# A change to a kernel

A Trainium2 kernel in Tile. Each change is traced through the code before it is run; then its result is given, and at the end why.

## The inputs

From the reference program:

~~~python
kernel_name = 'mk_hybrid_d1_jaxref_r4_6a0e86'
~~~

The reference program's inputs, by name, type and shape:

~~~text
L0_attn_a_x: float32 [4, 1024, 256]
L0_attn_a_w_qkv: float32 [768, 256]
L0_attn_a_w_gated: float32 [256, 256]
L0_attn_a_w_proj: float32 [256, 256]
L0_attn_a_gn_weight: float32 [256]
L0_attn_a_gn_bias: float32 [256]
L0_attn_b_time_maa_x: float32 [256]
L0_attn_b_time_maa_wkvrg: float32 [5, 256]
L0_attn_b_tm_w1: float32 [256, 160]
L0_attn_b_tm_w2: float32 [5, 32, 256]
L0_attn_b_time_decay: float32 [256]
L0_attn_b_td_w1: float32 [256, 64]
L0_attn_b_td_w2: float32 [64, 256]
L0_attn_b_time_faaaa: float32 [16, 16]
L0_attn_b_Wr: float32 [256, 256]
L0_attn_b_Wk: float32 [256, 256]
L0_attn_b_Wv: float32 [256, 256]
L0_attn_b_Wg: float32 [256, 256]
L0_attn_b_Wo: float32 [256, 256]
L0_attn_b_ln_w: float32 [256]
L0_attn_b_ln_b: float32 [256]
L0_ffn_Wg: float32 [8, 256]
L0_ffn_bg: float32 [8]
L0_ffn_w1: float32 [8, 512, 256]
L0_ffn_w2: float32 [8, 256, 256]
~~~

## The kernel

This version passes the check below. Parts that the changes do not touch are left out, as marked.

~~~python
from contextlib import ExitStack
import numpy as np
import concourse.bass as bass
import concourse.tile as tile
from concourse import mybir
from concourse.ap import dram_disjoint_views
from concourse._compat import with_exitstack
F32 = mybir.dt.float32
I32 = mybir.dt.int32
AF = mybir.ActivationFunctionType
ALU = mybir.AluOpType
AX = mybir.AxisListType
P = 128
B, T, C = 4, 1024, 256
KC = C // P
BLK = 512
NB = T // BLK
NT = BLK // P
H, D = 16, 16
GH = P // D
E = 8
DFF = 512
EPS = 1e-5
NEG = -3.0e38
GRP = 4
NBLK = B * NB
TT = NBLK * NT
NSL = 2 * TT + E - 1
HB = NBLK // 2
HT = HB * NT
FULL = 2 * HT - E + 1
W = C + 4
N_OUT = 2 * TT * P
O_ID = 0
O_KEY = O_ID + P
O_TRI = O_KEY + E
# ... lines 37 to 43 stand in the diff
O_CAUSAL = 0
O_GAMMA = O_CAUSAL + P
O_PAR = O_GAMMA + KC * P
N_RET = O_PAR + 2
N_AVG = P
O_SEL = 0
O_SUM = O_SEL + 4 * 32
N_CORE = O_SUM + P
O_CEN = 0
O_VAR = O_CEN + P
O_REP = O_VAR + KC * 32
N_TAIL = O_REP + KC * P
A_RET = N_KEEP
A_AVG = A_RET + N_RET
A_CORE = A_AVG + N_AVG
A_TAIL = A_CORE + N_CORE
A_PICK = A_TAIL + N_TAIL
N_CONST = A_PICK + 4 * P
V_GNW, V_GNB, V_MAAX, V_MAA, V_DECAY, V_U, V_LNW, V_LNB = 0, 1, 2, 3, 8, 9, 10, 11
N_VEC = 12
@with_exitstack
def hybrid_kernel(
    ctx: ExitStack,
    tc: tile.TileContext,
    x: bass.AP,
    rope: bass.AP,
    consts: bass.AP,
    vecs: bass.AP,
    w_qkv: bass.AP,
    w_gated: bass.AP,
# ... lines 74 to 88 left out
):
    nc = tc.nc
    mm = nc.tensor.matmul
    F = bass.MemoryType.PSUM
    def pool(name, side="left"):
        return tc.alloc_tile_pool(name=name, bufs=1, side=side, reuse_waits="tile")
    def banks(name):
        return tc.alloc_tile_pool(name=name, bufs=1, space=F, reuse_waits="tile")
    keep = pool("keep")
    small = tc.alloc_tile_pool(name="small", bufs=4)
    ps = banks("ps")
    def psum(shape, name, tag="mm"):
        t = ps.tile([P, 512], F32, name=name, tag=tag, bufs=3 if tag == "mm" else 1)
        n = int(np.prod(shape[1:]))
        if len(shape) == 2:
            return t[:, :n]
        return t[:, :n].rearrange("p (a b) -> p a b", b=shape[2])
    cst = keep.tile([P, N_KEEP], F32, name="cst")
    nc.sync.dma_start(out=cst, in_=consts[:, 0:N_KEEP])
    res = {}
    def load_x(b):
        for k in range(NB):
            r = keep.tile([P, NT, C], F32, name=f"res{b}_{k}", tag=f"res{b}_{k}")
            nc.sync.dma_start(
                out=r, in_=x[b, k * BLK : (k + 1) * BLK, :].rearrange("(i p) c -> p i c", p=P)
            )
            res[b * NB + k] = r
    load_x(0)
    vec = keep.tile([P, KC, N_VEC], F32, name="vec")
    nc.sync.dma_start(out=vec, in_=vecs.rearrange("p (k n) -> p k n", k=KC))
    ident = cst[:, O_ID : O_ID + P]
    key = cst[:, O_KEY : O_KEY + E]
# ... lines 121 to 127 stand in the diff
    mhalf = keep.tile([P, NT], F32, name="mhalf")
    nc.gpsimd.memset(mhalf, -0.5)
    eps = keep.tile([P, 1], F32, name="eps")
    nc.gpsimd.memset(eps, EPS)
    def weight(src, name, where):
        n = src.shape[1]
        t = where.tile([P, KC, n], F32, name=name)
        nc.sync.dma_start(out=t, in_=src.rearrange("(k p) n -> p k n", p=P))
        return t
    def inv_sqrt(o, var, n, name, scale=1.0):
        t = small.tile([P, n], F32, name=name, tag=f"var{n}", bufs=2)
        nc.gpsimd.tensor_scalar(t, var, scale, EPS, ALU.mult, ALU.add)
        nc.gpsimd.tensor_tensor(o, t, mhalf[:, :n], ALU.pow)
    def stats_of(r, rstd, shift, who):
        mv = small.tile([P, NT, 2], F32, name=f"{who}mv", tag="mv")
        for i in range(NT):
            st = small.tile([P, 6], F32, name=f"{who}st", tag="st")
            nc.vector.bn_stats(st, r[:, i, :])
            nc.vector.bn_aggr(mv[:, i, :], st)
        inv_sqrt(rstd, mv[:, :, 1], NT, f"{who}ve")
        nc.gpsimd.tensor_scalar(shift, mv[:, :, 0], -1.0, None, ALU.mult)
        nc.gpsimd.tensor_tensor(shift, shift, rstd, ALU.mult)
    def across(xn, n, out, who):
        tp = psum([P, 2 * KC, P], f"{who}xtp").rearrange("p (i k) t -> p i k t", k=KC)
        for i in range(2):
            for k in range(KC):
                nc.tensor.transpose(tp[:, i, k, :], xn(2 * n + i)[:, k * P : (k + 1) * P], ident)
        nc.scalar.copy(out.rearrange("p k (i t) -> p i k t", i=2), tp)
    def project_part(zT, w, i, who):
        op = psum([P, 2, C], f"{who}op")
# ... lines 158 to 164 left out
    def retention(pt, pa, wide, wqkv, wgate, wproj):
        CH = T // P
# ... lines 167 to 171 left out
        slots = []
        for n in range(3):
            t = pa.tile([P, H, 2 * D], F32, name=f"a_vz{n}")
            nc.gpsimd.memset(t, 0.0)
            slots.append(t)
        def normed(bk):
            r = res[bk]
            rstd = small.tile([P, NT], F32, name="a_rstd", tag="rstd")
            shift = small.tile([P, NT], F32, name="a_shift", tag="shift")
            stats_of(r, rstd, shift, "a_")
            xn = pa.tile([P, NT, C], F32, name="a_xn", tag="a_xn", bufs=1)
            for i in range(NT):
                nc.vector.tensor_scalar(
                    xn[:, i, :], r[:, i, :], rstd[:, i : i + 1], shift[:, i : i + 1],
# ... lines 186 to 200 left out
        def table(i):
# ... lines 202 to 253 left out
        def results(i):
# ... lines 255 to 287 left out
        def spread_in(b):
            st = small.tile([P, KC, NB, 6], F32, name="a_stats", tag="a_stats", bufs=2)
            mv = small.tile([P, KC, 2], F32, name="a_gmv", tag="a_gmv", bufs=2)
            for g in range(KC):
                for k in range(NB):
# ... lines 293 to 307 left out
        def scale_of(b):
# ... lines 309 to 313 left out
            rstd = small.tile([P, KC], F32, name="a_rs", tag="a_rs", bufs=2)
            inv_sqrt(rstd, var, KC, "a_gve")
            scale = small.tile([P, KC], F32, name="a_scale", tag="a_scale", bufs=2)
            nc.vector.tensor_mul(scale, rstd, vec[:, :, V_GNW])
            shift = small.tile([P, KC], F32, name="a_shift", tag="a_shift", bufs=2)
            nc.vector.tensor_mul(shift, mean, scale)
            nc.vector.tensor_sub(shift, vec[:, :, V_GNB], shift)
            for k in range(NB):
                bk = b * NB + k
                for g in range(KC):
                    yn = pt.tile([P, BLK], F32, name="a_yn", tag="a_yn", bufs=2)
                    nc.scalar.activation(
                        yn, yT[b][:, g, k * BLK : (k + 1) * BLK], AF.Identity,
                        scale=scale[:, g : g + 1], bias=shift[:, g : g + 1],
                    )
                    nc.gpsimd.tensor_mul(gT[bk][:, g, :], yn, gT[bk][:, g, :])
        def plan(step, f, *a):
            fill[max(step, 0)].append((f, a))
        for bk in range(1, NBLK):
            for n in range(2):
                plan(bk * NT - 4 + n, turned, bk, n)
        for bk in range(NBLK):
            for m in range(KC):
                plan(bk * NT + 1 + m, gate, bk, m)
        for b in range(B):
            end = (b + 1) * CH
            plan(end, mean_of, b)
            plan(end + 1, scale_of, b)
            for k in range(NB):
                for i in range(0, NT, 2):
                    plan(end + 3 + k * NT // 2 + i // 2, lambda bk, i: add_part(
                        project_part(gT[bk], wproj, i, "a_"), res[bk], i), b * NB + k, i)
        def begin():
            table(0)
            table(1)
# ... lines 349 to 354 left out
            turn(0)
        def rest(i):
            for f, a in fill[i]:
                f(*a)
        def step(i):
            if i + 2 < N:
                table(i + 2)
            scores(i)
            if i + 1 < N:
                turn(i + 1)
            if i + 2 < N:
                products(i + 2)
            rest(i)
            if i % NT == 0 and i // NT + 2 < NBLK:
                normed(i // NT + 2)
            results(i)
            if i % CH == CH - 1:
                spread_in(i // CH)
        return begin, step, rest
    class Piece:
        def __init__(self, moe, start, blocks, prev=None):
            self.moe, self.start, self.prev = moe, start, prev
            self.apart = prev is None and moe.layer == 1
            self.nt = blocks * NT
        def sm(self, shape, name, dt=F32, bufs=1):
            t = ph.tile([P, int(np.prod(shape))], dt, name=name, tag=name, bufs=bufs)
            shape = [self.nt if n == HT else n for n in shape]
            t = t[:, : int(np.prod(shape))]
            return t if len(shape) == 1 else t.rearrange("p (a b) -> p a b", b=shape[1])
# ... lines 384 to 391 stand in the diff
            nc.scalar.activation(
                xn, res[self.start + i // NT][:, i % NT, :], AF.Identity,
                scale=self.rstd[:, i : i + 1], bias=self.shift[:, i : i + 1],
            )
        def tokens(self, n):
            xn = self.xn = [ph.tile([P, C], F32, name="m_xn", tag="m_xn", bufs=4) for i in range(NT)]
            for i in range(NT):
                self.normed(xn[i], n * NT + i)
        def turned(self):
            tT = self.tT = ph.tile([P, KC, BLK], F32, name="m_tT", tag="m_tT", bufs=1)
            for m in range(2):
                across(lambda i: self.xn[i], m, tT[:, :, 2 * m * P : (2 * m + 2) * P], "m_")
        def logits(self, n):
            self.tokens(n)
            self.turned()
            self.product()
        def product(self):
            tT = self.tT
            lp = self.lp = psum([P, NT, E], "m_lp")
            for i in range(NT):
                for c in range(KC):
                    mm(lp[:, i, :], lhsT=tT[:, c, i * P : (i + 1) * P], rhs=wr[:, c, :],
                       start=(c == 0), stop=(c == KC - 1))
        def biased(self, n):
            nc.vector.tensor_add(
                self.logit[:, n * NT : (n + 1) * NT, :], self.lp,
                bias.unsqueeze(1).to_broadcast([P, NT, E]),
            )
        def route(self):
# ... lines 421 to 426 left out
        def tmp(self, shape, name):
            if not self.apart:
                return self.sm(shape, name)
            n = int(np.prod(shape))
# ... lines 431 to 433 left out
        def routing(self):
            sm, tmp, logit, nt = self.sm, self.tmp, self.logit, self.nt
            def wide(t):
                return t.unsqueeze(2).to_broadcast([P, nt, E])
            def per(t, n=nt):
                return t.unsqueeze(1).to_broadcast([P, n, E])
            def each(t, n=nt):
                return t.unsqueeze(2).to_broadcast([P, E, n])
            if self.apart:
                self.bank("m_choice")
            tops, hots, wheres = [], [], []
            cur = logit
            eq = tmp([HT, E], "m_eq")
            for n in range(2):
                top = (tmp, sm)[n]([HT], f"m_top{n}")
                nc.vector.tensor_reduce(top, cur, AX.X, ALU.max)
                nc.vector.tensor_tensor(eq, cur, wide(top), ALU.is_equal)
                nc.vector.tensor_mul(eq, eq, per(key))
                where = sm([HT], f"m_where{n}")
                nc.vector.tensor_reduce(where, eq, AX.X, ALU.max)
                hot = (tmp, sm)[n]([HT, E], f"m_hot{n}")
                nc.vector.tensor_tensor(hot, eq, wide(where), ALU.is_equal)
                if n == 0:
                    cur = tmp([HT, E], "m_rest")
                    nc.vector.scalar_tensor_tensor(cur, hot, NEG, logit, ALU.mult, ALU.add)
                tops.append(top)
                wheres.append(where)
                hots.append(hot)
                if n == 0:
                    yield
            both = sm([HT, E], "m_both")
# ... lines 465 to 471 stand in the diff
            nc.scalar.activation(ex, dif, AF.Exp)
            if self.apart:
                hot = sm([HT, E], "m_hot0")
                nc.scalar.copy(hot, hots[0])
                hots[0] = hot
            yield
            both = both.rearrange("p i e -> p e i")
            rp = psum([P, 512], "m_rank")
            self.room, self.col = rp, 2 * nt * E
            rank, cnt = (rp[:, n * nt * E : (n + 1) * nt * E].rearrange(
                "p (e i) -> p e i", e=E) for n in range(2))
            mm(rank, lhsT=before, rhs=both, start=True, stop=True)
            mm(cnt, lhsT=every, rhs=both, start=True, stop=True)
            nc.vector.tensor_copy(tag[:, :, 2], dest[:, self.start * NT : self.start * NT + nt])
            yield
            if self.apart:
                each_cnt = sm([E, HT], "m_cnt")
                nc.scalar.copy(each_cnt, cnt)
            else:
                each_cnt = cnt
            run = tmp([E, HT], "m_run")
            nc.vector.tensor_tensor_scan(
                run.rearrange("p e i -> p (e i)"), chains[nt], cnt.rearrange("p e i -> p (e i)"),
                0.0, ALU.mult, ALU.add,
            )
            den = tmp([HT], "m_den")
            nc.vector.tensor_scalar_add(den, ex, 1.0)
            nc.vector.reciprocal(tag[:, :, 0], den)
            nc.vector.scalar_tensor_tensor(
                tag[:, :, 1], den, -2.0, tag[:, :, 0], ALU.add, ALU.mult)
            def pages(t, total, n, op=ALU.is_gt, first=0):
                more = (ph if n == HT else px).tile([P, E, n], F32, name="m_more", tag=f"m_more{n}")
                nc.vector.tensor_tensor(
                    more, each(total, n), steps[:, first : first + n].unsqueeze(1).to_broadcast(
# ... lines 506 to 508 left out
            def firsts(name, count, start):
                behind = sm([E], f"{name}_behind")
                nc.vector.tensor_tensor_scan(behind, every[:, 0:E], count, start, ALU.mult, ALU.add)
                t = sm([E], name)
                nc.vector.tensor_sub(t, behind, count)
                return t, behind[:, E - 1 : E]
            def begins(name, first, cap):
                t = sm([E], name)
                nc.vector.scalar_tensor_tensor(t, first, float(P), cap, ALU.mult, ALU.subtract)
                return t
            prev, last = self.prev, run[:, :, nt - 1]
            part, rise, low = tmp([E], "m_part"), tmp([E], "m_rise"), tmp([E], "m_low")
            cap = sm([E], "m_cap")
            if prev is None:
                self.order = 0
                full = pages(tmp([E], "m_whole"), last, HT, ALU.is_ge, 1)
                self.pages = pages(sm([E], "m_pages0"), last, HT)
# ... lines 526 to 532 left out
                self.counts = sm([E], "m_counts0")
# ... lines 534 to 537 left out
            else:
                k = self.order = prev.order + 1
                self.counts = sm([E], f"m_counts{k}")
                nc.vector.tensor_add(self.counts, prev.counts, last)
                self.pages = pages(sm([E], f"m_pages{k}"), self.counts, TT)
                nc.vector.tensor_sub(part, self.pages, prev.pages)
                f, self.used = firsts(f"m_first{k + 1}", part, prev.used)
                self.segments = prev.segments + [f]
                nc.vector.tensor_scalar_mul(cap, prev.pages, float(P))
                high = begins("m_high", f, cap)
                nc.vector.tensor_sub(rise, high, prev.open)
                nc.vector.tensor_add(cap, cap, prev.open)
                nc.vector.tensor_add(low, prev.open, prev.counts)
                self.open = sm([E], f"m_open{k}")
                nc.vector.scalar_tensor_tensor(
                    self.open, part, 0.0, rise, ALU.is_gt, ALU.mult)
                nc.vector.tensor_add(self.open, self.open, prev.open)
            if not self.apart:
                yield
            off = sm([E, HT], "m_off")
            nc.vector.tensor_sub(off, run, each_cnt)
            nc.vector.tensor_add(off, off, each(low))
            slot = cnt if self.apart else sm([E, HT], "m_eq")
            nc.vector.tensor_add(slot, rank, off)
            new = sm([E, HT], "m_rest")
            nc.vector.tensor_tensor(new, slot, each(cap), ALU.is_ge)
            nc.vector.tensor_mul(new, new, each(rise))
            nc.vector.tensor_add(slot, slot, new)
            if not self.apart:
                yield
            self.at = []
            for n in range(2):
                t = sm([HT, E], "m_rest")
# ... lines 571 to 577 stand in the diff
            moe = self.moe
            lo, n = (0, FULL) if self.prev is None else (FULL, NSL - FULL)
            where = ph if lo == 0 else px
            at = number[:, lo : lo + n]
            if k == 0:
                moe.expert_of = where.tile([P, n], F32, name="m_of", tag=f"m_of{lo}")
            of, f = moe.expert_of, self.segments[k]
            reach = where.tile([P, n, E - 1], F32, name="m_reach", tag=f"m_reach{lo}")
            nc.vector.tensor_tensor(
                reach, at.unsqueeze(2).to_broadcast([P, n, E - 1]),
                f[:, 1:E].unsqueeze(1).to_broadcast([P, n, E - 1]), ALU.is_ge)
            if k == 0:
                nc.vector.tensor_reduce(of, reach, AX.X, ALU.add)
            else:
                more = px.tile([P, n], F32, name="m_ofs", tag="m_ofs")
                nc.vector.tensor_reduce(more, reach, AX.X, ALU.add)
                nc.vector.tensor_add(of, of, more)
                nc.vector.tensor_scalar(more, at, f[:, 0:1], -float(E - 1), ALU.is_ge, ALU.mult)
                nc.vector.tensor_add(of, of, more)
            if k == 0 and lo == 0 or self.start + self.nt // NT == NBLK and k == self.order + 1:
                ofi = where.tile([P, n], I32, name="m_ofi", tag=f"m_ofi{lo}")
                nc.vector.tensor_copy(ofi, of)
                for j in range(n):
                    moe.ofi[lo + j] = ofi[0:1, j : j + 1]
                moe.ofs.append((lo, of))
        def send(self, i):
            row = ph.tile([P, W], F32, name="m_row", tag="m_row", bufs=6)
            self.normed(row[:, 0:C], i)
            nc.scalar.copy(row[:, C:W], self.tag[:, i, :])
            for n in range(2):
                nc.gpsimd.indirect_dma_start(
                    out=self.moe.sends[2 * (self.start * NT + i) + n][:, :],
                    out_offset=bass.IndirectOffsetOnAxis(ap=self.at[n][:, i : i + 1], axis=0),
# ... lines 611 to 617 stand in the diff
            self.slots = tc.dram_tile([NSL * P, W], F32, name=f"xg_all{layer}")
# ... lines 619 to 627 stand in the diff
            self.group = {lo + i: (g, i) for g, (lo, n) in enumerate(self.groups) for i in range(n)}
        def get(self, g):
            lo, n = self.groups[g]
            src = self.early if g > 1 and lo < FULL else self.slots
            t = self.xg[g] = px.tile([P, GRP, W], F32, name="m_xg", tag="m_xg", bufs=2)
            nc.sync.dma_start(
                out=t[:, 0:n, :],
                in_=src[lo * P : (lo + n) * P, :].rearrange("(j p) c -> p j c", p=P),
            )
        def fetch(self, j):
            g, i = self.group[j]
            if i == 0:
                self.get(g)
            tp = px2.tile([P, KC, P], F32, name="m_xtp", tag="m_xtp", bufs=2)
            for c in range(KC):
                nc.tensor.transpose(tp[:, c, :], self.xg[g][:, i, c * P : (c + 1) * P], ident)
            self.xt[j] = px.tile([P, KC, P], F32, name="m_xt", tag="m_xt", bufs=2)
            nc.scalar.copy(self.xt[j], tp)
        def up(self, j):
            hp = psum([P, DFF], "m_hp")
            for c in range(KC):
                mm(hp, lhsT=self.xt[j][:, c, :],
                   rhs=w1a[:, bass.ds(self.ev[j], 1), c, :].rearrange("p o n -> p (o n)"),
                   start=(c == 0), stop=(c == KC - 1))
            sg = px.tile([P, C], F32, name="m_sg", tag="m_sg", bufs=2)
            nc.scalar.activation(sg, hp[:, 0:C], AF.Silu)
            self.act[j] = px.tile([P, C], F32, name="m_a", tag="m_a", bufs=2)
            nc.vector.tensor_mul(self.act[j], hp[:, C : 2 * C], sg)
            g, i = self.group[j]
            if i == 0:
                n = self.groups[g][1]
                tags = self.xg[g][:, 0:n, C:W]
                lo, of = self.ofs[0 if j < FULL else 1]
                second = px.tile([P, GRP], F32, name="m_second", tag="m_second", bufs=2)[:, 0:n]
                p = self.share[g] = px.tile([P, GRP], F32, name="m_share", tag="m_share", bufs=2)
                to = self.to[g] = px.tile([P, GRP], I32, name="m_to", tag="m_to", bufs=2)
                nc.vector.tensor_tensor(
                    second, tags[:, :, 3], of[:, j - lo : j - lo + n], ALU.not_equal)
                nc.vector.tensor_mul(p[:, 0:n], tags[:, :, 1], second)
                nc.vector.tensor_add(p[:, 0:n], p[:, 0:n], tags[:, :, 0])
                nc.vector.scalar_tensor_tensor(
                    second, second, float(TT * P), tags[:, :, 2], ALU.mult, ALU.add)
# ... lines 670 to 681 left out
            for c in range(KC):
                mm(op, lhsT=self.aT[j][:, c, :],
                   rhs=w2a[:, bass.ds(self.ev[j], 1), c, :].rearrange("p o n -> p (o n)"),
                   start=(c == 0), stop=(c == KC - 1))
            g, i = self.group[j]
            y = px.tile([P, C], F32, name="m_y", tag="m_y", bufs=4)
            nc.scalar.activation(y, op, AF.Copy, scale=self.share[g][:, i : i + 1])
            nc.gpsimd.indirect_dma_start(
                out=self.scatters[j][:, :],
                out_offset=bass.IndirectOffsetOnAxis(ap=self.to[g][:, i : i + 1], axis=0),
                in_=y, in_offset=None,
            )
        def expert(self, j):
            self.ev[j] = nc.tensor.value_load(self.ofi[j], min_val=0, max_val=E - 1)
        def tiles(self, extra):
            self.fetch(0)
            self.expert(0)
            for j in range(NSL + 2):
                if j + 1 < NSL:
                    self.fetch(j + 1)
                if j < NSL:
                    self.up(j)
                if j + 1 < NSL:
                    self.expert(j + 1)
                if 0 <= j - 1 < NSL:
                    self.turn(j - 1)
                if j > 1:
                    self.down(j - 2)
                for f, *a in extra.get(j, ()):
                    f(*a)
# ... lines 712 to 718 stand in the diff
            )
        def take(self, i):
            bk = i // NT
            r = res[bk][:, i % NT, :]
            for n in range(2):
                nc.vector.tensor_add(r, self.rows[i][:, n, :], r)
            self.done(bk, i % NT)
        def join(self, n):
            bk, c = divmod(n, 2)
            row = c * TT * P + bk * BLK
            nc.gpsimd.dma_start(
                out=res[bk],
                in_=self.results[row : row + BLK, :].rearrange("(i p) c -> p i c", p=P),
                accum_op=ALU.add,
            )
        def done(self, bk, i):
            if self.layer == 1 and i == NT - 1:
                b, k = divmod(bk, NB)
                nc.sync.dma_start(
                    out=out[b, k * BLK : (k + 1) * BLK, :].rearrange("(i p) c -> p i c", p=P),
                    in_=res[bk],
                )
    def rwkv(pi, w):
        st = [dict() for _ in range(NBLK)]
        vds = [[tc.dram_tile([P, 2 * BLK], F32, name=f"v_all{n}{g}") for g in range(KC)]
               for n in range(2)]
        def half(where, name, bufs=2):
            return where.tile([P, BLK], F32, name=name, tag=name, bufs=bufs)
        def full(where, name, bufs=2, n=BLK):
            return where.tile([P, KC, n], F32, name=name, tag=name, bufs=bufs)
        def stats(j):
            d = st[j]
            r = res[j]
            d["rstd"] = small.tile([P, NT], F32, name="w_rstd", tag="rstd")
            d["shift"] = small.tile([P, NT], F32, name="w_shift", tag="shift")
            stats_of(r, d["rstd"], d["shift"], "w_")
        def normed(j):
            d = st[j]
            r = res[j]
            if "rstd" not in d:
                stats(j)
            rstd, shift = d["rstd"], d["shift"]
            xn = d["xn"] = pi.tile([P, NT, C], F32, name="w_xn", tag="w_xn", bufs=1)
            for i in range(NT):
                nc.scalar.activation(xn[:, i, :], r[:, i, :], AF.Identity,
                                     scale=rstd[:, i : i + 1], bias=shift[:, i : i + 1])
            xT = d["xT"] = full(pi, "w_xT", n=BLK + 1)
            if j % NB == 0:
# ... lines 767 to 778 left out
        def mix(j, part):
            d = st[j]
            if part == 0:
                dst, lo, n = half(pi, "w_m0", 1), 0, P
            else:
                dst, lo, n = pi.tile([32, BLK], F32, name="w_m1", tag="w_m1", bufs=1), P, 32
            d["m", part] = dst
            mp = psum([P, BLK], "w_mp")
            for c in range(KC):
                mm(mp[:n, :], lhsT=w["tm_now"][:, c, lo : lo + n], rhs=d["now"][:, c, :],
                   start=(c == 0), stop=False)
            for c in range(KC):
                mm(mp[:n, :], lhsT=w["tm_old"][:, c, lo : lo + n], rhs=d["xT"][:, c, 0:BLK],
                   start=False, stop=(c == KC - 1))
            nc.scalar.activation(dst, mp[:n, :], AF.Tanh)
        def deltas(j, parts):
            d = st[j]
            dps = []
            def product(f, c):
# ... lines 798 to 801 left out
                dps.append((f, c, dp))
            def mixed():
                for f, c, dp in dps:
# ... lines 805 to 808 left out
                    if f in (0, 2) and j >= NBLK - 2:
# ... lines 810 to 893 left out
        def ready(j, n, h):
# ... lines 895 to 898 left out
            if j % NB == 0:
# ... lines 900 to 903 left out
        def run(j, n, h, between=()):
# ... lines 905 to 908 left out
            for q in range(2):
                nc.vector.tensor_tensor_scan(
                    s[:, q, 1 : BLK + 1], wk[:, 0, :], vb[:, q, :],
                    0.0 if j % NB == 0 else st[j - 1]["carry"][:, n, 2 * h + q : 2 * h + q + 1],
# ... lines 913 to 921 left out
        def carried(j, n):
            d = st[j]
            if j % NB < NB - 1:
# ... lines 925 to 963 left out
        def root(j):
# ... lines 965 to 968 left out
            for i in range(4):
                rows = slice(32 * i, 32 * i + 32)
                nc.vector.scalar_tensor_tensor(
                    w["rstd"][rows, i * P : (i + 1) * P], e[rows, :], 1.5, y[rows, :],
                    ALU.add, ALU.mult,
                )
        def spread_out(j, g):
            rp = st[j]["rp"] = psum([P, BLK], "w_rp")
            mm(rp, lhsT=w["rep"][:, g, :], rhs=w["rstd"], start=True, stop=True)
# ... lines 978 to 994 left out
        first = [
# ... lines 996 to 1024 left out
        late = {
# ... lines 1026 to 1054 left out
        def at(parts, j):
            return [(f, j + dj, *a) for dj, f, *a in parts if 0 <= j + dj < NBLK]
# ... lines 1057 to 1059 left out
        def prepare(n):
            do(first[n] if n >= 0 else [(0, stats)], 0)
        def step(j, n, middle, front):
            def filled(m):
                if j + m // 16 < NBLK:
                    fill(j + m // 16, m % 16)
            def mixing(h):
                if (n, h) in given and j + 1 < NBLK:
# ... lines 1068 to 1080 left out
            if following[0] < NBLK:
                for h in range(2):
                    ready(*following, h)
            do(late[n], j)
# ... lines 1085 to 1090 left out
        def finish(n):
            if n == 0:
                sums(NBLK - 1, 7)
            else:
                do(rest[n - 1], NBLK - 1)
        return prepare, step, finish
    def rwkv_inputs(pi):
# ... lines 1098 to 1111 left out
        for n, src in (("v", w_v), ("g", w_g)):
            t = pi.tile([P, KC, C], F32, name=f"w_{n}")
            flat = pi.tile([P, KC, C], F32, name=f"w_{n}0", tag="w_xf", bufs=4)
            nc.sync.dma_start(out=flat, in_=src.rearrange("(k p) n -> p k n", p=P))
# ... lines 1116 to 1124 left out
    def rwkv_rest(w):
# ... lines 1126 to 1129 left out
        after = pct.tile([P, N_TAIL], F32, name="tail_c")
# ... lines 1131 to 1138 left out
        w["ln"] = ln = pct.tile([P, KC, N_VEC], F32, name="w_ln")
        w["lnw"], w["lnb"] = ln[:, :, V_LNW : V_LNW + 1], ln[:, :, V_LNB : V_LNB + 1]
        w["rstd"] = pct.tile([P, BLK], F32, name="w_rstd")
        nc.gpsimd.memset(w["rstd"], 0.0)
        total = w["sum"]
        w["sum"] = pcs.tile([P, KC, P], F32, name="w_sum")
        for g in range(KC):
            nc.vector.tensor_scalar_mul(w["sum"][:, g, :], total, vec[:, g, V_U : V_U + 1])
    def rwkv_last(w, q):
        if q == 0:
            nc.sync.dma_start(out=w["after"], in_=consts[:, A_TAIL:A_PICK])
        for i in range(4):
            rows = slice(32 * q + GH * i, 32 * q + GH * (i + 1))
            nc.sync.dma_start(
                out=w["o"][rows, :, :],
                in_=w_o.rearrange("(g h n) c -> n h g c", g=KC, n=D)[4 * i + q],
            )
            nc.sync.dma_start(
                out=w["ln"][rows, :, :],
                in_=vecs.rearrange("(h n) (k m) -> n h k m", n=D, k=KC)[4 * i + q],
            )
    wr = weight(router, "wr", keep)
    bias = keep.tile([P, E], F32, name="bias")
    nc.sync.dma_start(out=bias, in_=router_b.partition_broadcast(P))
    ph = pool("ph")
    def room(where):
        return (where.tile([P, E, KC, DFF], F32, name="w1a"),
                where.tile([P, E, KC, C], F32, name="w2a"))
    def load(t, src, experts=range(E), eng=nc.sync):
        for e in experts:
# ... lines 1169 to 1175 stand in the diff
    ret_c = prm.tile([P, N_RET], F32, name="ret_c")
    nc.sync.dma_start(out=ret_c, in_=consts[:, A_RET:A_AVG])
    wqkv = weight(w_qkv, "wqkv", prm)
    wgate = weight(w_gated, "wgate", prm)
    avg = prt.tile([P, P], F32, name="avg")
    nc.sync.dma_start(out=avg, in_=consts[:, A_AVG:A_CORE])
    wproj = weight(w_proj, "wproj", prt)
    causal = ret_c[:, O_CAUSAL : O_CAUSAL + P]
    gamma = ret_c[:, O_GAMMA : O_GAMMA + KC * P].rearrange("p (g c) -> p g c", g=KC)
    even = ret_c[:, O_PAR : O_PAR + 1]
    odd = ret_c[:, O_PAR + 1 : O_PAR + 2]
    zero = prm.tile([P, W], F32, name="zero")
    nc.gpsimd.memset(zero, 0.0)
    blanks = [(t, lo, min(GRP, NSL - lo)) for t in moes for lo in range(0, NSL, GRP)]
    def clear(n):
        t, lo, k = blanks[n]
        nc.sync.dma_start(
            out=t.slots[lo * P : (lo + k) * P, :].rearrange("(j p) c -> p j c", p=P),
            in_=zero.unsqueeze(1).to_broadcast([P, k, W]),
        )
    begin, step, rest = retention(prt, prm, wide, wqkv, wgate, wproj)
    begin()
    for b in range(1, B):
        load_x(b)
    CHUNKS = B * T // P
    PARTS = 6
    m, mid = moes[0].pieces[:2]
    for i in range(CHUNKS):
        step(i)
        if i == 4:
# ... lines 1206 to 1210 left out
        if i in (13, 15, 20, 22):
            m.block((13, 15, 20, 22).index(i))
        if i in (14, 16, 21, 23):
            m.logits((14, 16, 21, 23).index(i))
            m.biased((14, 16, 21, 23).index(i))
        if i in (23, 24):
            for _ in range((2, 4)[i - 23]):
                m.route()
        if i == 26:
            m.table(0)
        if i >= 25:
            for t in range(3 * (i - 25), min(3 * (i - 24), HT)):
                m.send(t)
        if i in (28, 30):
            mid.block((i - 28) // 2)
        if i == 29:
            mid.logits(0)
            mid.biased(0)
        if i == 31:
            mid.tokens(1)
    prm.release()
    wide.release()
    des = tc.manual_schedule(engines={mybir.EngineType.DVE, mybir.EngineType.Pool})
    des.__enter__()
    pw1b = pool("pw1b", "right")
    w2a = pw1b.tile([P, E, KC, C], F32, name="w2a")
    load(w2a, w2)
    px = pool("px", "right")
    px2 = banks("px2")
# ... lines 1240 to 1263 stand in the diff
        made["w"] = rwkv_inputs(pi)
        made["rwkv"] = rwkv(pi, made["w"])
    moe = moes[0]
    mid, end = moe.pieces[1:]
    add(0, mid.turned)
    add(0, mid.product)
    add(0, mid.biased, 1)
    for n in range(7):
        add(n, rest, CHUNKS + n)
    add(5, end.block, 0)
# ... lines 1274 to 1282 stand in the diff
    pi, w = made["pi"], made["w"]
    prepare, wstep, finish = made["rwkv"]
    px2.release()
    px.release()
    pw1b.release()
    pw1.release()
    pct, pcs, pwk = pool("pct", "right"), pool("pcs", "right"), banks("pwk")
    queue = tc.manual_schedule(engines={mybir.EngineType.SP})
    queue.__enter__()
    rwkv_rest(w)
# ... lines 1293 to 1299 stand in the diff
        add(3 * i + 1, back.join, 2 * HB + i)
    for i in range(HT):
        add(SENT[i], next_a.send, i)
    for n in range(2 * HB - 1):
        m = [p for p in moe.pieces if p.start <= n][-1]
        add(8 * n + 15, m.block, n - m.start)
        add(8 * n + 16, m.tokens, n - m.start)
        fronts[8 * n + 18] = [(m.turned,)]
        add(8 * n + 19, m.product)
        mids[8 * n + 20] = [(m.biased, n - m.start)]
    for n in (44, 44, 45, 46):
        add(n, next_a.route)
    add(62, next_a.table, 0)
    for n in (61, 62, 63):
        add(n, mid.route)
    for j in range(NBLK):
        for n in range(8):
            wstep(j, n, mids.get(8 * j + n, []), fronts.get(8 * j + n, []))
            if j == 0 and 1 <= n <= 4:
                rwkv_last(w, n - 1)
            for f, *a in extra.get(8 * j + n, ()):
                f(*a)
            if j == NBLK - 1 and n == 1:
                pi.release()
                pw2 = pool("pw2")
                w1a, w2a = room(pw2)
            if j == NBLK - 1 and n > 1:
                for t, src in ((w1a, w1), (w2a, w2)):
                    load(t, src, range((n - 2) * E // 6, (n - 1) * E // 6), nc.scalar)
    finish(0)
    queue.__exit__(None, None, None)
    pwk.release()
    pcs.release()
# ... lines 1333 to 1354 stand in the diff
        p.release()
def rope_tables():
    f = np.float32
    half = np.arange(0, D, 2, dtype=f)
    inv = (f(1.0) / f(10000.0) ** (half / f(D))).astype(f)
    t = np.arange(T, dtype=f)
    freq = np.repeat(t[:, None] * inv[None, :], 2, axis=-1).astype(f)
    sv = ((half + f(0.4 * D)) / f(1.4 * D)).astype(f)
    scale = np.repeat(sv[None, :] ** ((t - T // 2) / f(512.0))[:, None], 2, axis=-1)
    freq, scale = freq.astype(np.float64), scale.astype(np.float64)
    gamma = (f(1.0) - f(2.0) ** (f(-5.0) - np.arange(H, dtype=f))).astype(np.float64)
    pos = np.arange(T) % P
    up = gamma[None, :] ** pos[:, None]
    sign = np.where(np.arange(D) % 2 == 0, -1.0, 1.0)
    out = np.empty((T, 2, 2, H, D), np.float64)
    for j, (s, g) in enumerate(((scale * D**-0.5, up), (1.0 / scale, 1.0 / up))):
        out[:, 0, j] = (np.cos(freq) * s)[:, None, :] * g[:, :, None]
        out[:, 1, j] = (np.sin(freq) * s * sign)[:, None, :] * g[:, :, None]
    out = out.reshape(T // P, P, 2 * 2 * C).transpose(1, 0, 2)
    return np.ascontiguousarray(out.reshape(P, -1).astype(f))
def constants():
    c = np.zeros((P, N_CONST), np.float32)
    i = np.arange(P)
    block = i[:, None] // D == i[None, :] // D
    c[:, O_ID : O_ID + P] = np.eye(P)
    c[:, O_KEY : O_KEY + E] = np.arange(E, 0, -1)
# ... lines 1381 to 1388 stand in the diff
    m = c[:, A_RET:]
    m[:, O_CAUSAL : O_CAUSAL + P] = i[:, None] <= i[None, :]
    for g in range(KC):
        gamma = 1.0 - 2.0 ** (-5.0 - (GH * g + i // D))
        m[:, O_GAMMA + g * P : O_GAMMA + (g + 1) * P] = block * (gamma**P)[:, None]
    m[:, O_PAR] = (i // D) % 2 == 0
    m[:, O_PAR + 1] = (i // D) % 2 == 1
    c[:, A_AVG : A_AVG + P] = block / D
    m = c[:, A_CORE:]
    head = i % GH
    r = np.arange(32)
    for j in range(4):
        c[:, A_PICK + j * P : A_PICK + (j + 1) * P] = (
            (i // GH % 4 == j)[:, None] & (head[:, None] == i[None, :] // D))
        m[:, O_SEL + j * 32 : O_SEL + (j + 1) * 32] = (
            (i[:, None] // D == r[None, :] % GH) & (r[None, :] // GH == j))
    m[:, O_SUM : O_SUM + P] = i[:, None] // D == head[None, :]
    m = c[:, A_TAIL:]
    same = head[:, None] == head[None, :]
    m[:, O_CEN : O_CEN + P] = np.eye(P) - same / D
    for g in range(KC):
        m[:, O_VAR + g * 32 : O_VAR + (g + 1) * 32] = (
            (head + GH * g)[:, None] == np.arange(32)[None, :]) / D
        m[:, O_REP + g * P : O_REP + (g + 1) * P] = (i % 32)[:, None] == (head + GH * g)[None, :]
    return c
def kernel(**inputs):
    import concourse.bacc as bacc
    from concourse.bass_utils import run_bass_kernel_spmd
    g = {k: np.asarray(v) for k, v in inputs.items()}
# ... lines 1418 to 1420 left out
    vecs = np.stack(rows).reshape(N_VEC, KC, P).transpose(2, 1, 0).reshape(P, KC * N_VEC)
# ... lines 1422 to 1445 left out
    for name, v in given.items():
        v = np.ascontiguousarray(v)
# ... lines 1448 to 1455 left out
    return r.results[0]["out_0"]
~~~

## The check

Each version is built for the chip and then run in the instruction-level simulator with its race detector on. The run must end, and the outputs must be finite and agree with the reference within bounds. A version can fail by a data race, a semaphore race, a deadlock, NaN or inf, wrong values, a read of memory that it has not written, or a refusal by the build. The simulator fills memory that was never written with NaN and refuses most reads of bytes that still belong to an earlier tile. Tile gives a tile its slot at its first write; tiles of one tag take their slots in the order in which the code first writes them, while other ready work may be reordered; a deadlock over slots is found when the kernel is built.

## Change 1, to the kernel above

~~~diff
--- before.py
+++ after.py
@@ -37,7 +37,7 @@
 O_ALL = O_TRI + P
 O_STEP = O_ALL + P
 O_CHAIN = O_STEP + TT
-O_NUM = O_CHAIN + HT * E + NB * NT * E
+O_NUM = O_CHAIN + (HT + NB * NT + NT) * E
 O_DEST = O_NUM + NSL
 O_PAD = O_DEST + TT
 N_KEEP = O_PAD + NSL
@@ -121,7 +121,10 @@
     before = cst[:, O_TRI : O_TRI + P]
     every = cst[:, O_ALL : O_ALL + P]
     steps = cst[:, O_STEP : O_STEP + TT]
-    chains = {HT: cst[:, O_CHAIN : O_CHAIN + HT * E], NB * NT: cst[:, O_CHAIN + HT * E : O_NUM]}
+    chains, lo = {}, O_CHAIN
+    for n in (HT, NB * NT, NT):
+        chains[n] = cst[:, lo : lo + n * E]
+        lo += n * E
     number = cst[:, O_NUM : O_NUM + NSL]
     dest = cst[:, O_DEST : O_DEST + TT]
     void = cst[:, O_PAD : O_PAD + NSL]
@@ -384,8 +387,8 @@
         def block(self, n):
             if n == 0:
                 self.logit = self.sm([HT, E], "m_logit")
-                self.rstd = self.sm([HT], "m_rstd", bufs=2)
-                self.shift = self.sm([HT], "m_shift", bufs=2)
+                self.rstd = self.sm([HT], "m_rstd", bufs=3)
+                self.shift = self.sm([HT], "m_shift", bufs=3)
             cols = slice(n * NT, (n + 1) * NT)
             stats_of(res[self.start + n], self.rstd[:, cols], self.shift[:, cols], "m_")
         def normed(self, xn, i):
@@ -465,7 +468,7 @@
             nc.vector.tensor_add(both, hots[0], hots[1])
             dif = tmp([HT], "m_dif")
             nc.vector.tensor_sub(dif, tops[1], tops[0])
-            tag = self.tag = sm([HT, 4], "m_tag", bufs=2)
+            tag = self.tag = sm([HT, 4], "m_tag", bufs=3)
             nc.vector.tensor_scalar(
                 tag[:, :, 3], wheres[0], -1.0, float(E), ALU.mult, ALU.add)
             ex = sm([HT], "m_ex")
@@ -571,7 +574,7 @@
                 nc.vector.tensor_mul(t, hots[n], slot.rearrange("p e i -> p i e"))
                 f = tmp([HT], f"m_atf{n}")
                 nc.vector.tensor_reduce(f, t, AX.X, ALU.add)
-                a = sm([HT], f"m_at{n}", I32, bufs=2)
+                a = sm([HT], f"m_at{n}", I32, bufs=3)
                 nc.vector.tensor_copy(a, f)
                 self.at.append(a)
         def table(self, k):
@@ -611,7 +614,7 @@
                     in_=row, in_offset=None,
                 )
     class Moe:
-        def __init__(self, layer):
+        def __init__(self, layer, pieces):
             self.layer = layer
             self.xg, self.to, self.ev, self.xt, self.act, self.aT = {}, {}, {}, {}, {}, {}
             self.rows, self.share, self.ofi, self.ofs = {}, {}, {}, []
@@ -619,9 +622,10 @@
             *self.sends, self.early = dram_disjoint_views(self.slots, 2 * TT + 1)
             self.results = tc.dram_tile([N_OUT + NSL * P, C], F32, name=f"y_all{layer}")
             *self.scatters, self.back = dram_disjoint_views(self.results, NSL + 1)
-            self.pieces = [Piece(self, 0, HB)]
-            for n in range(HB, NBLK, NB):
-                self.pieces.append(Piece(self, n, NB, self.pieces[-1]))
+            self.pieces, n = [], 0
+            for k in pieces:
+                self.pieces.append(Piece(self, n, k, self.pieces[-1] if n else None))
+                n += k
             self.groups = [(0, 1)] + [
                 (lo, min(GRP, end - lo)) for start, end in ((1, FULL), (FULL, NSL))
                 for lo in range(start, end, GRP)]
@@ -712,7 +716,8 @@
         def ask(self, i, where=None):
             y = self.rows[i] = (where or px).tile(
                 [P, 2, C], F32, name="m_back", tag="m_back", bufs=8 if where else 3)
-            src = self.back if 2 <= i < HT else self.results
+            first = [i - NT * p.start for p in self.pieces if i >= NT * p.start][-1]
+            src = self.back if first >= 2 and i < TT - NT else self.results
             nc.sync.dma_start(
                 out=y,
                 in_=src[0:N_OUT, :].rearrange("(n i p) c -> i p n c", n=2, p=P)[i],
@@ -1169,7 +1174,7 @@
             eng.dma_start(out=t[:, e, :, :], in_=src[e].rearrange("(k p) n -> p k n", p=P))
     ctx.enter_context(
         tc.manual_schedule(engines={mybir.EngineType.PE, mybir.EngineType.Activation}))
-    moes = [Moe(n) for n in range(2)]
+    moes = [Moe(0, (HB, NB, NB)), Moe(1, (HB, NB, 1, 1))]
     pw1 = pool("pw1", "right")
     prt, prm = pool("prt"), pool("prm")
     wide = banks("wide")
@@ -1240,24 +1245,21 @@
     extra, made = {}, {}
     def add(j, f, *a):
         extra.setdefault(j, []).append((f, *a))
-    def pieces_sent(mid, end, logits):
-        for i in range(mid.nt):
-            add(4 + i, mid.send, i)
-        for n, j in logits:
-            add(j, end.logits, n)
-            add(j, end.biased, n)
-        for n in range(PARTS):
-            add((9, 9, 10, 11, 11, 11)[n], end.route)
-        for i in range(end.nt):
-            add(12 + i, end.send, i)
-        add(6, mid.table, 0)
-        add(7, mid.table, 1)
-        add(14, mid.table, 2)
-        add(18, end.table, 3)
-    def back_to(moe):
-        for i in range(HT):
-            add(FULL + 16 + i, moe.ask, i)
-            add(FULL + 18 + i, moe.take, i)
+    def pieces_sent(moe):
+        j = 4
+        for p in moe.pieces[1:]:
+            for i in range(p.nt):
+                add(j + i, p.send, i)
+            j += p.nt
+        for k, j in enumerate((6, 7, 14, 18, 20)[: len(moe.pieces) + 1]):
+            add(j, moe.pieces[max(k - 1, 1)].table, k)
+    def back_to(moe, pieces):
+        for p in pieces:
+            lo, hi = p.start * NT, p.start * NT + p.nt
+            start = 2 * hi + E - 1 + 2
+            for i in range(lo, hi):
+                add(start + i - lo, moe.ask, i)
+                add(start + 2 + i - lo, moe.take, i)
     def inputs():
         prt.release()
         pi = made["pi"] = pool("pi")
@@ -1274,9 +1276,14 @@
     add(7, end.block, 1)
     for j in (1, 1, 2, 2, 3, 3):
         add(j, mid.route)
-    pieces_sent(mid, end, ((0, 7), (1, 9)))
+    for n, j in ((0, 7), (1, 9)):
+        add(j, end.logits, n)
+        add(j, end.biased, n)
+    for j in (9, 9, 10, 11, 11, 11):
+        add(j, end.route)
+    pieces_sent(moe)
     add(FULL + 4, inputs)
-    back_to(moe)
+    back_to(moe, moe.pieces[:1])
     for n in range(-1, 8):
         add(FULL + 23 + 3 * n if n >= 0 else FULL + 22, lambda n: made["rwkv"][0](n), n)
     moe.tiles(extra)
@@ -1293,7 +1300,7 @@
     prepare(8)
     prepare(9)
     back, moe = moes
-    next_a, mid, end = moe.pieces
+    next_a, mid, late, end = moe.pieces
     extra, mids, fronts = {}, {}, {}
     SENT = (47, 48, 50, 52, 54, 55, 56, 57, 57, 58, 58, 59, 59, 60, 60, 61)
     for i in range(2 * HB):
@@ -1333,22 +1340,28 @@
     px = pool("px", "right")
     px2 = banks("px2")
     extra = {}
-    add(0, end.logits, 0)
-    add(0, end.biased, 0)
+    add(0, late.logits, 0)
+    add(0, late.biased, 0)
     for j, n in ((0, 1), (1, 2), (3, 3), (4, 4), (5, 5), (6, 6), (6, 7)):
         add(j, finish, n)
-    add(6, end.block, 1)
+    add(6, end.block, 0)
     for n, j in enumerate((1, 2, 3)):
         add(j, mid.route)
-    pieces_sent(mid, end, ((1, 8),))
-    back_to(moe)
+    for j in (4, 4, 5, 6, 6, 7):
+        add(j, late.route)
+    add(8, end.logits, 0)
+    add(8, end.biased, 0)
+    for j in (9, 9, 10, 11, 11, 12):
+        add(j, end.route)
+    pieces_sent(moe)
+    back_to(moe, moe.pieces[:3])
     moe.tiles(extra)
     px2.release()
     px.release()
     pe = pool("pe", "right")
-    for i in range(HT, TT):
+    for i in range(TT - NT, TT):
         moe.ask(i, pe)
-    for i in range(HT, TT):
+    for i in range(TT - NT, TT):
         moe.take(i)
     des.__exit__(None, None, None)
     for p in (pe, pct, pw2, ph, ps, small, keep):
@@ -1381,8 +1394,10 @@
     c[:, O_TRI : O_TRI + P] = i[:, None] < i[None, :]
     c[:, O_ALL : O_ALL + P] = 1.0
     c[:, O_STEP : O_STEP + TT] = P * np.arange(TT)
-    c[:, O_CHAIN : O_CHAIN + HT * E] = np.arange(HT * E) % HT > 0
-    c[:, O_CHAIN + HT * E : O_NUM] = np.arange(NB * NT * E) % (NB * NT) > 0
+    lo = O_CHAIN
+    for n in (HT, NB * NT, NT):
+        c[:, lo : lo + n * E] = np.arange(n * E) % n > 0
+        lo += n * E
     c[:, O_NUM : O_NUM + NSL] = np.arange(NSL)
     c[:, O_DEST : O_DEST + TT] = P * np.arange(TT) + i[:, None]
     c[:, O_PAD : O_PAD + NSL] = N_OUT + P * np.arange(NSL) + i[:, None]
~~~

### Trace

1. Hunks in order.
- `O_NUM` moves up by NT*E = 32 columns; `chains` gains key NT.
- `m_rstd`, `m_shift`, `m_tag`, `m_at0/1` go from 2 to 3 slots.
- `Moe` takes a list of block counts and chains its pieces.
- `ask` picks `back` or `results` per piece.
- `moes` becomes (4,2,2) for layer 0 and (4,2,1,1) for layer 1.
- `pieces_sent` and `back_to` are rewritten.
- Layer 0's logits and routes are added separately.
- Layer 1 unpacks `mid, late, end`, with new steps for both; its tail shrinks from 16 to 4 row tiles.
- `constants` fills the third chain.

2. Numbers: NB=2, NT=4, NBLK=8, TT=32, HB=4, HT=16, NSL=71, FULL=25. Pieces of layer 1 start at blocks 0, 4, 6, 7 with nt 16, 8, 4, 4.

3. Do the constants agree? Kernel and host both walk `for n in (HT, NB * NT, NT)` from `O_CHAIN`: offsets 0, 128, 192, ending at 224 = (16+8+4)*8, which is `O_NUM`. Later offsets derive from it. `chains[nt]` for nt=4 is 32 wide, and the scanned `cnt` is E*nt = 32 wide. Shapes agree, and the host writes every column.

4. Is each routing part called the right number of times? When not `apart`, the yields come after n==0, after Exp, after `m_rank`, and twice under `if not self.apart`; that makes six calls. `mid`: three at steps 61 to 63 and three at j=1,2,3. `late`: 4,4,5,6,6,7. `end`: 9,9,10,11,11,12. All six each, and no two pieces overlap in the single-slot tags (`m_eq`, `m_hot0`, `m_cap`): mid ends at 3, late at 7.

5. Who writes late's and end's statistics? `range(2 * HB - 1)` gives n=0..6; n=6 selects `late`, whose `block(0)` lands at 63, while tokens at 64 never run and `late.logits(0)` at j=0 replaces them. `end.block(0)` runs at key 6 after `finish(6)` and `finish(7)` in list order, reading res[7]. `end.logits` follows at 8. `m_logit` has one slot: late's is first written at j=0, after mid's last read in its part 1 at 61; end's is written at 8, after late's last read at 4. No cycle appears.

6. Four pieces over three slots: `end.block` at 6 needs the slot of `next_a`'s `m_rstd`, whose last reader is a send at step 61. `m_tag` and `m_at` for end come at 9 and 12, again reusing next_a's. Mid's sends (4 to 11) and late's (12 to 15) keep their own two slots. Three suffice.

7. Sends: j=4..11 mid, 12..15 late, 16..19 end. Each starts after its part 6 (3, 7, 12). The first group through `slots` past FULL is lo=25, fetched at j=24, so all 64 sends precede it in code and the whole-buffer read depends on them. Groups before that use `early`, over the 25 pages that are full from piece 0; those cannot receive later rows.

8. Tables: layer 1 zips five keys: k=0,1,2 to mid at 6, 7, 14; k=3 to late at 18; k=4 to end at 20. Each later piece appends one segment, so indices 2, 3, 4 exist in mid, late and end, given two segments from piece 0 (those lines are left out; the older code used the same indexing for table 2). The closing test needs start+blocks = 8 and `k == self.order + 1`: end has order 3 and k=4. Late gives 7, so it does not fire early. `expert(25)` is called at j=24, after `ofi` is filled at 20. Layer 0 gets four keys, 18 closing with order 2.

9. Can a row be asked for before it has been scattered? Pages used after `hi` tiles are at most 2*hi+7.
- Piece 0: hi=16, start 41, as `FULL+16`.
- Mid: hi=24, at most 55 pages (0..54); start 57, by which time `down(55)` is issued.
- Late: hi=28, at most 63 pages (0..62); start 65, `down(63)` issued.
- Takes end at 70, within the 73 trips.

10. `back` carries no dependency on the scatters. What orders ask 18? i=16 and 17 have `first` 0 and 1 and read `results`, so they wait for every earlier scatter. All asks share tag `m_back`, first written in code order on the SP queue; ask 18 is issued behind the waits of 16 and 17. Late: 24, 25 through `results`, then 26, 27. Later scatters hit only later pieces' rows or pads, because every row of a finished piece sits in a page below its bound. In the tail `i < TT - NT` is false, so 28..31 all read `results`.

11. Does the added full-buffer read form a cycle? Ask 16 at 57 waits for scatters up to 55 and for the `m_back` slot freed by take 13 at 56. Scatter 56 then waits for ask 16's read. The chain only runs forward.

12. Results: takes 16..27 write res[4..6] after the last send, at 19. `done` emits blocks 4, 5, 6 within the tiles, and block 7 in the tail. Every block is written once.

13. PSUM: late's `m_rank` holds one of three `mm` banks from j=5 to 6, across `up(6)`, `down(4)`, `finish(6)` and `finish(7)`. Might the finishes need more than two banks at once? Their `rest` lists are left out. Mid's rank is already held from 63 to 2, across `finish(0)`, `finish(1)`, `finish(2)`, `up` and `late.logits`. That shows such holding is workable, but not for finishes 6 and 7 specifically.

14. Space: `m_first4`, its behind, `m_counts3`, `m_pages3`, `m_open3` at 32 bytes each, plus 64+64+256+128 for the slots and 128 for constants, come to under 1 KiB. The total cannot be formed.

15. Layer 0: end's logits now precede mid's sends within a key. Their buffers are separate, and single-bank routing is unchanged, so only the queue order shifts.

16. Forecast: no fault follows from the printed lines. The riskiest new access is the `back` read of ask 18, closed by asks 16 and 17 going through `results` at 57, after `down(55)`. The residual risk is bank holding in unseen finish lines and unseen space. The version should pass.

Verdict before the run: it passes the check (chance of passing: 78 in 100).

### Result

The version passed the check. It also gave the right result on a Trainium2 chip.

## Why change 1 passed

A near version deadlocked:

~~~text
DeadlockException: Deadlock detected!
Tile m_xg_11908 (needed by I-11909, InstDMACopy from kernel.py::637) is waiting for a slot of tag 'm_xg' (without tag= or offset=, a tile's tag is its name) of pool 'px' (bufs=2); all of that tag's slots are held by m_xg_11420, m_xg_11705.
Tile m_rstd_11286 (needed by I-11303, InstTensorTensor from kernel.py::143) is waiting for a slot of tag 'm_rstd' (without tag= or offset=, a tile's tag is its name) of pool 'ph' (bufs=2); all of that tag's slots are held by m_rstd_10799, m_rstd_9890.
If the tiles on a line above must be live at the same time, raise bufs= for their tag or give some of them another tag.
[cut]
~~~

From that version to this one:

~~~diff
--- before.py
+++ after.py
@@ -388,6 +388,6 @@
             if n == 0:
                 self.logit = self.sm([HT, E], "m_logit")
-                self.rstd = self.sm([HT], "m_rstd", bufs=2)
-                self.shift = self.sm([HT], "m_shift", bufs=2)
+                self.rstd = self.sm([HT], "m_rstd", bufs=3)
+                self.shift = self.sm([HT], "m_shift", bufs=3)
             cols = slice(n * NT, (n + 1) * NT)
             stats_of(res[self.start + n], self.rstd[:, cols], self.shift[:, cols], "m_")
@@ -469,5 +469,5 @@
             dif = tmp([HT], "m_dif")
             nc.vector.tensor_sub(dif, tops[1], tops[0])
-            tag = self.tag = sm([HT, 4], "m_tag", bufs=2)
+            tag = self.tag = sm([HT, 4], "m_tag", bufs=3)
             nc.vector.tensor_scalar(
                 tag[:, :, 3], wheres[0], -1.0, float(E), ALU.mult, ALU.add)
@@ -575,5 +575,5 @@
                 f = tmp([HT], f"m_atf{n}")
                 nc.vector.tensor_reduce(f, t, AX.X, ALU.add)
-                a = sm([HT], f"m_at{n}", I32, bufs=2)
+                a = sm([HT], f"m_at{n}", I32, bufs=3)
                 nc.vector.tensor_copy(a, f)
                 self.at.append(a)
~~~

The riskiest place is the fourth piece of layer 1. When `add(6, end.block, 0)` runs, `mid` still has sends at 6 to 11 and `late` at 12 to 15, each reading its own `m_rstd`. Three slots hold `next_a`, `mid` and `late`; `end` takes `next_a`'s, last read by its send at step 61. `bufs=3` keeps this right, likewise for `m_shift` and `m_tag`. `m_at` for `end` is first written at 12, after `mid`'s last send at 11, so in code order only `late`'s is still to be read then.

With `bufs=2`, `late` already sits in `next_a`'s old slot, so `end` must wait for `mid`. The message shows this: `m_rstd_11286`, needed by I-11303, an InstTensorTensor that is likely the `ALU.pow` on Pool in `inv_sqrt`, waits for a slot; the holders `m_rstd_10799` and `m_rstd_9890` are likely those of `late` and `mid`.

The cycle follows from the code. Activation runs in written order under `manual_schedule`. `add(8, end.logits, 0)` is added before `pieces_sent(moe)`, so at key 8 it normalises with `end`'s `rstd` ahead of `mid`'s last four sends, which alone free the slot. The `m_xg` wait is likely a consequence of the stalled queues. That `m_tag` alone would deadlock at two is not run.

The rule that slots are taken at first write comes from the check's description; the message names the tiles that hold them.

The trace in hindsight. The forecast was right. Step 6 decided it: `end` reuses the slot of `next_a`, and `mid` and `late` keep theirs, so "Three suffice". It did not derive the cycle that two slots give.

Step 7 is false in "Groups before that use `early`": `get` says `self.early if g > 1 and lo < FULL`, so groups 0 and 1 (lo 0 and 1) read `slots`. Both are fetched by j=0, before `mid`'s sends begin at 4, so nothing breaks. Step 16 puts asks 16 and 17 both at 57; `back_to` adds ask 17 at 58, which changes nothing.

Steps 13 and 14 rested on left-out lines; the pass settles the build's space and the bank holding across `finish(6)` and `finish(7)`. Step 8 took piece 0's two segments from unseen lines. The read of `back` in step 10 passed the race detector, and the chip run gave the right result.

To carry over. When a chain of pieces gets one more member, count for each shared tag how many members still have readers queued at the new member's first write. If the slots are not more than that count, check whether an in-order engine needs the new tile before it reaches those readers.
